# A change to a kernel

A Trainium2 kernel in Tile. Each change is traced through the code before it is run; then its result is given, and at the end why.

## The inputs

From the reference program:

~~~python
kernel_name = 'mk_perceiver_d2_seqx_r2_9aad09'
~~~

The reference program's inputs, by name, type and shape:

~~~text
x: float32 [16, 64, 512]
ctx_512: float32 [16, 1601, 256]
L0_xattn_Wq: float32 [512, 512]
L0_xattn_bq: float32 [512]
L0_xattn_Wk: float32 [256, 512]
L0_xattn_bk: float32 [512]
L0_xattn_Wv: float32 [256, 512]
L0_xattn_bv: float32 [512]
L0_xattn_Wo: float32 [512, 512]
L0_xattn_bo: float32 [512]
L0_attn_W_logA: float32 [16, 1, 32]
L0_attn_b_logA: float32 [16, 1]
L0_attn_W_XBC: float32 [16, 160, 32]
L0_attn_b_XBC: float32 [16, 160]
L0_attn_W_gate: float32 [16, 32, 32]
L0_attn_b_gate: float32 [16, 32]
L0_attn_W_out: float32 [512, 512]
L0_attn_b_out: float32 [512]
L0_ffn_router_w: float32 [16, 512]
L0_ffn_router_b: float32 [16]
L0_ffn_w1: float32 [2048, 512]
L0_ffn_b1: float32 [2048]
L0_ffn_w2: float32 [512, 2048]
L0_ffn_b2: float32 [512]
L1_xattn_Wq: float32 [512, 512]
L1_xattn_bq: float32 [512]
L1_xattn_Wk: float32 [256, 512]
L1_xattn_bk: float32 [512]
L1_xattn_Wv: float32 [256, 512]
L1_xattn_bv: float32 [512]
L1_attn_Wq: float32 [512, 64]
L1_attn_Wk: float32 [512, 64]
L1_attn_Wv: float32 [512, 512]
L1_ffn_w_gate: float32 [1536, 512]
L1_ffn_w_up: float32 [1536, 512]
L1_ffn_w_down: float32 [512, 1536]
~~~

## The kernel

This version passes the check below. Parts that the changes do not touch are left out, as marked.

~~~python
import math
from contextlib import ExitStack
import concourse.bass as bass
import concourse.tile as tile
from concourse import mybir
from concourse._compat import with_exitstack
from concourse.masks import make_identity
F32 = mybir.dt.float32
AF = mybir.ActivationFunctionType
ALU = mybir.AluOpType
AX = mybir.AxisListType
PSUM = bass.MemoryType.PSUM
P = 128
B, LQ, D = 16, 64, 512
NT = B * LQ
G = NT // P
LK, CD = 1601, 256
KC = (LK + P - 1) // P
KQ = ((0, 401), (401, 400), (801, 400), (1201, 400))
KB = ((0, 512), (512, 512), (1024, 512), (1536, 65))
NBLK, TOPK = 16, 4
FI = 1536
FC = FI // P
LN_EPS = 1e-5
NEG = -1.0e30
EARLY = 6
NORM0 = {18: (0,), 19: (1,), 20: (2,), 21: (3,), 30: (4, 5), 31: (6,)}
NPREP = 31
RND = 12582912.0
QMAX = 32767.0
C_BQ0, C_BK0, C_BB, C_BC, C_BG, C_B1, C_BQ1, C_BK1, NCOL = 0, 4, 8, 16, 24, 28, 44, 48, 52
R_BV0, R_BO0, R_BX, R_BOUT, R_B2, R_BV1, R_BA, R_RB, NROW = (
    0, 512, 1024, 1536, 2048, 2560, 3072, 3088, 3104)
def nkeys(c):
    return min(P, LK - c * P)
@with_exitstack
def perceiver_kernel(ctx: ExitStack, tc: tile.TileContext, x_d, ctxT_d, ctx_d, cols_d, rows_d,
# ... lines 38 to 41 left out
    def pool(stack, name, bufs=1, side="left", **kw):
        return stack.enter_context(
            tc.tile_pool(name=name, bufs=bufs, side=side, reuse_waits="tile", **kw))
    def mm(out, lhsT, rhs, start=True, stop=True):
        pe.matmul(out, lhsT=lhsT, rhs=rhs, start=start, stop=stop)
    turn = [0]
    def evac(out, in_):
        turn[0] += 1
        if turn[0] % 2:
            v.tensor_copy(out, in_)
        else:
            s.copy(out, in_)
    const = pool(ctx, "const")
    small = pool(ctx, "small", bufs=4)
    x = const.tile([P, G, D], F32, name="x", tag="x")
    cols = const.tile([P, NCOL], F32, name="cols", tag="cols")
    nc.sync.dma_start(out=cols, in_=cols_d)
    ident = const.tile([P, P], F32, name="ident", tag="ident")
    make_identity(nc, ident)
    eps = const.tile([P, 1], F32, name="eps", tag="eps")
    gp.memset(eps, LN_EPS)
    def col(at, n=1):
        return cols[:, at:at + n]
    early = ctx.enter_context(ExitStack())
    wpool = pool(early, "wpool", bufs=3, side="right")
    rpool = pool(early, "rpool", side="right")
    def load_w(name, src):
        n = src.shape[1]
        t = wpool.tile([P, n], F32, name=name, tag="w", padded_shape=[P, 2080])
        nc.sync.dma_start(out=t, in_=src)
        return t
    wkv0 = wpool.tile([P, 2048], F32, name="wkv0", tag="w", padded_shape=[P, 2080])
    nc.sync.dma_start(out=wkv0[:, :1024], in_=wkv0_d[:, :1024])
    rows = rpool.tile([P, NROW], F32, name="rows", tag="rows")
    def row(at, n=D):
        return rows[:, at:at + n]
    xnT = const.tile([P, 4, NT], F32, name="xnT", tag="xnT")
    lnp = pool(ctx, "lnp", bufs=2)
    st = const.tile([P, G, 6], F32, name="st", tag="st")
    mv = const.tile([P, G, 2], F32, name="mv", tag="mv")
    rstd = const.tile([P, G], F32, name="rstd", tag="rstd")
    def free(ins):
        return ins
    def ln_stats(g, pin=free):
        pin(v.bn_stats(st[:, g, :], x[:, g, :]))
        pin(v.bn_aggr(mv[:, g, :], st[:, g, :]))
    def ln_scale(g0, g1, pin=free):
        pin(s.activation(rstd[:, g0:g1], mv[:, g0:g1, 1], AF.Sqrt, bias=eps))
        pin(v.reciprocal(rstd[:, g0:g1], rstd[:, g0:g1]))
    def ln_norm(g, pin=free):
        xn = lnp.tile([P, D], F32, name="xn", tag="xn")
        pin(v.tensor_scalar(xn, x[:, g, :], mv[:, g, 0:1], rstd[:, g:g + 1],
                            ALU.subtract, ALU.mult))
        return xn
    def ln_transpose(g, xn, ps_pool, pin=free, dst=None, seen=None):
        ps = ps_pool.tile([P, 4, P], F32, name="ps", tag="mm")
        for c in range(4):
            pin(pe.transpose(ps[:, c, :], xn[:, c * P:(c + 1) * P], ident))
        dst = xnT if dst is None else dst
        pin(s.copy(dst[:, :, g * P:(g + 1) * P], ps))
        if seen is not None:
            seen(g, ps)
    def ln_out(g, ps_pool, **kw):
        ln_transpose(g, ln_norm(g), ps_pool, **kw)
    def add_rows(bias):
        for g in range(G):
            gp.tensor_tensor(x[:, g, :], x[:, g, :], bias, ALU.add)
    dram = pool(ctx, "dram", space=bass.MemoryType.DRAM)
    grid = [dram.tile([P, 512], F32, name=f"grid{n}", tag=f"grid{n}") for n in range(3 * FC)]
    pieces = ([wgate_d[f * P:(f + 1) * P, :] for f in range(FC)]
              + [wup_d[f * P:(f + 1) * P, :] for f in range(FC)]
              + [wdown_d[o * P:(o + 1) * P, k * 512:(k + 1) * 512]
                 for o in range(4) for k in range(3)])
    raw = {}
    def piece_load(n, prep):
        w = prep.tile([P, 16, 32], F32, name="w", tag="wraw")
        raw[n] = (w, prep.tile([P, 16], F32, name="wsc", tag="wsc"),
                  prep.tile([P, 16], F32, name="winv", tag="winv"))
        nc.sync.dma_start(out=w, in_=pieces[n].rearrange("p (b i) -> p b i", b=16))
    def piece_scale(n, pin=free):
        w, sc, inv = raw[n]
        pin(v.tensor_reduce(sc, w, AX.X, ALU.max, apply_absolute_value=True))
        pin(v.tensor_scalar(sc, sc, 1.0 / 7.0, 1e-12, ALU.mult, ALU.max))
        pin(v.reciprocal(inv, sc))
        pin(gp.tensor_tensor(w, w, inv.unsqueeze(2).to_broadcast([P, 16, 32]), ALU.mult))
    def piece_round(n, pin=free):
        w, sc, inv = raw.pop(n)
        pin(v.tensor_scalar(w, w, RND, RND, ALU.add, ALU.subtract))
        pin(gp.tensor_tensor(w, w, sc.unsqueeze(2).to_broadcast([P, 16, 32]), ALU.mult))
        nc.sync.dma_start(out=grid[n], in_=w.rearrange("p b i -> p (b i)"))
    with ExitStack() as st1:
        ctxp = pool(st1, "ctxp", bufs=2)
        qop = pool(st1, "qop")
        qo = xnT
        ctxT = {}
        def load_ctx(b):
            ctxT[b] = ctxp.tile([P, 2, LK], F32, name="ctxT", tag="ctxT")
            nc.sync.dma_start(out=ctxT[b], in_=ctxT_d[b].rearrange("(c p) k -> p c k", p=P))
        ones = qop.tile([P, P], F32, name="ones", tag="ones")
        gp.memset(ones, 1.0)
        ktp = pool(st1, "ktp", bufs=2)
        vp = pool(st1, "vp", bufs=2 * KC)
        ps_mm = pool(st1, "ps_mm", bufs=2, space=PSUM)
        pin = tc.keep_in_program_order
        def pmm(out, lhsT, rhs, start=True, stop=True):
            pin(pe.matmul(out, lhsT=lhsT, rhs=rhs, start=start, stop=stop))
        kts, vts, sts, rms, nms, accs, avs = {}, {}, {}, {}, {}, {}, {}
        def k_proj(u, i, z):
            b, c = u // 2, 2 * (u % 2) + i
            o, n = KQ[z]
            if z == 0:
                kts[u, i] = ktp.tile([P, LK], F32, name="kt", tag="kt")
            ps = ps_mm.tile([P, 512], F32, name="ps", tag="mm")
            for d in range(2):
                pmm(ps[:, :n], wkv0[:, 0, d, c * P:(c + 1) * P], ctxT[b][:, d, o:o + n],
                    d == 0, d == 1)
            pin(s.activation(kts[u, i][:, o:o + n], ps[:, :n], AF.Identity, bias=col(C_BK0 + c)))
        def v_proj(u, k):
            n = nkeys(k)
            b, e = u // 2, 256 * (u % 2)
            t = vts[u, k] = vp.tile([P, 256], F32, name="vt", tag="vt")
            ps = ps_mm.tile([P, 256], F32, name="ps", tag="mm")
            for i in range(2):
                pmm(ps[:n, :], ctxT[b][:, i, k * P:k * P + n], wkv0[:, 1, i, e:e + 256],
                    i == 0, i == 1)
            pin(v.tensor_tensor(t[:n, :], ps[:n, :], row(R_BV0 + e, 256)[:n, :], ALU.add))
        def flat(u):
            return sts[u]
        def by_head(t):
            return t.rearrange("p (r i j q) -> p r j i q", r=2, i=2, j=2)
        def scores(u, g):
            ks = range(4 * g, min(4 * g + 4, KC))
            m = nkeys(ks[-1])
            if g == 0:
                sts[u] = stp.tile([P, KC, 512], F32, name="st", tag="st")
            st = sts[u]
            sc = ps_sc.tile([P, 2, 4, 2 * P], F32, name="sc", tag="sc")
            for k in ks:
                for i in range(2):
                    for r in range(2):
                        rows_ = slice(64 * r, 64 * r + 64)
                        pmm(sc[:m, r, k - ks[0], i * P:(i + 1) * P],
                            kts[u, i][rows_, k * P:k * P + m], qds[u % 2][rows_, i, :])
            for r in range(2):
                pin(s.copy(st[:m, ks[0]:ks[-1] + 1, r * 256:(r + 1) * 256], sc[:m, r, 0:len(ks)]))
        def diagonal(u):
            b, c = u // 2, 2 * (u % 2)
            for j in range(4):
                r = slice(32 * j, 32 * j + 32)
                pin(gp.tensor_copy(qds[u % 2][r, :, (j % 2) * LQ:(j % 2 + 1) * LQ],
                                   qo[r, c:c + 2, b * LQ:(b + 1) * LQ]))
        def running_max(u, k):
            f = flat(u)
            if k == 2:
                rms[u] = mxp.tile([P, 2, 512], F32, name="rm", tag="rm")
                pin(v.tensor_tensor(rms[u], f[:, 0:2, :], f[:, 2:4, :], ALU.max))
            elif k + 1 < KC:
                pin(v.tensor_tensor(rms[u], rms[u], f[:, k:k + 2, :], ALU.max))
            else:
                m = nkeys(k)
                pin(v.tensor_tensor(rms[u][:m, 0], rms[u][:m, 0], f[:m, k, :], ALU.max))
        def maxima(u):
            ps = ps_mx.tile([P, 4, P], F32, name="mt", tag="mx")
            for j in range(4):
                pin(pe.transpose(ps[:, j, :], rms[u][:, 0, j * P:(j + 1) * P], ident))
            nms[u] = mxp.tile([P, 4], F32, name="nm", tag="nm", bufs=2)
            pin(v.tensor_reduce(nms[u], ps, AX.X, ALU.max, negate=True))
        def shift(u):
            nb = ps_mx.tile([P, 4, P], F32, name="nb", tag="mx")
            for j in range(4):
                pin(pe.transpose(nb[:, j, :], nms[u][:, j:j + 1].to_broadcast([P, P]), ident))
            nb = nb.rearrange("p j e -> p (j e)")
            f = flat(u)
            for k in range(0, KC, 2):
                n = min(2, KC - k)
                m = nkeys(k + n - 1)
                pin(v.tensor_tensor(f[:m, k:k + n, :], f[:m, k:k + n, :],
                                    nb[:m].unsqueeze(1).to_broadcast([m, n, 512]), ALU.add))
        def exps(u, k):
            n = min(2, KC - k)
            m = nkeys(k + n - 1)
            f = flat(u)
            pin(s.activation(f[:m, k:k + n, :], f[:m, k:k + n, :], AF.Exp))
            if u == 2 * B - 1:
                return
            if k == 2:
                accs[u] = mxp.tile([P, 2, 512], F32, name="acc", tag="acc")
                pin(gp.tensor_tensor(accs[u], f[:, 0:2, :], f[:, 2:4, :], ALU.add))
            elif 2 < k and n == 2:
                pin(gp.tensor_tensor(accs[u], accs[u], f[:, k:k + 2, :], ALU.add))
            elif n == 1:
                pin(gp.tensor_tensor(accs[u][:, 0], accs[u][:, 0], accs[u][:, 1], ALU.add))
                pin(gp.tensor_tensor(accs[u][:m, 0], accs[u][:m, 0], f[:m, k, :], ALU.add))
        def attend(u, i):
            st = sts[u]
            if i == 0:
                avs[u] = ps_av.tile([P, 2, 2, LQ], F32, name="av", tag="av")
            for k in range(KC):
                n = nkeys(k)
                for j in range(4):
                    e = (4 * i + j) * 32
                    pmm(avs[u][32 * j:32 * j + 32, 0, i, :], vts[u, k][:n, e:e + 32],
                        by_head(st[:n, k, :])[:, j // 2, j % 2, i, :], k == 0, k == KC - 1)
        def sum_up(u, parts):
            for z, (t, n) in enumerate(parts):
                for j in range(4):
                    pmm(avs[u][32 * j:32 * j + 32, 1, :, :], ones[:n, 0:32],
                        by_head(t[:n, :])[:, j // 2, j % 2, :, :], z == 0, z == len(parts) - 1)
        def divide(u):
            b, hf = u // 2, u % 2
            rs = mxp.tile([P, 2, LQ], F32, name="rs", tag="rs")
            pin(v.reciprocal(rs, avs[u][:, 1]))
            pin(v.tensor_tensor(qo[:, 2 * hf:2 * hf + 2, b * LQ:(b + 1) * LQ], avs[u][:, 0], rs,
                                ALU.mult))
        def project(g):
            po = ps_mm.tile([P, 512], F32, name="ps", tag="mm")
            for i in range(4):
                pmm(po, qo[:, i, g * P:(g + 1) * P], wo0[:, i, :], i == 0, i == 3)
            pin(v.tensor_tensor(x[:, g, :], x[:, g, :], po, ALU.add))
        U = 2 * B
        ctxT[0] = ctxp.tile([P, 2, LK], F32, name="ctxT", tag="ctxT")
        for z, (o, n) in enumerate(KQ):
            nc.sync.dma_start(out=ctxT[0][:, :, o:o + n], in_=ctxT_d[0, :, o:o + n].rearrange(
                "(c p) k -> p c k", p=P))
            if z == 0:
                for g in range(G):
                    nc.sync.dma_start(out=x[:, g, :], in_=x_d[g * P:(g + 1) * P, :])
        wq0 = load_w("wq0", wq0_d).rearrange("p (c e) -> p c e", c=4)
        nc.sync.dma_start(out=wkv0[:, 1024:], in_=wkv0_d[:, 1024:])
        nc.sync.dma_start(out=rows, in_=rows_d.partition_broadcast(P))
        wkv0 = wkv0.rearrange("p (k c e) -> p k c e", k=2, c=2)
        load_ctx(1)
        for z in range(4):
            for i in range(2):
                k_proj(0, i, z)
        with ExitStack() as stq:
            xtp = pool(stq, "xtp0")
            psq = pool(stq, "psq0", bufs=4, space=PSUM)
            xn0 = xtp.tile([P, 4, NT], F32, name="xn0", tag="xn0")
            for g in range(G):
                ln_stats(g)
            ln_scale(0, G)
            for g in range(G):
                ln_out(g, psq, dst=xn0)
            for h in range(2):
                for e in range(4):
                    ps = psq.tile([P, 512], F32, name="ps", tag="mm")
                    for c in range(4):
                        mm(ps, wq0[:, c, e * P:(e + 1) * P], xn0[:, c, h * 512:(h + 1) * 512],
                           c == 0, c == 3)
                    v.tensor_scalar(qo[:, e, h * 512:(h + 1) * 512], ps, col(C_BQ0 + e),
                                    1.0 / math.sqrt(32), ALU.add, ALU.mult)
        for k in range(EARLY):
            v_proj(0, k)
        wo0 = wpool.tile([P, 4, D], F32, name="wo0", tag="w", padded_shape=[P, 4, 520])
        for m in range(4):
            for r in range(2):
                j = 2 * (m % 2) + r
                nc.sync.dma_start(
                    out=wo0[32 * j:32 * j + 32, m // 2::2, :],
                    in_=wo0_d[32 * m:32 * m + 32].rearrange(
                        "p (g r e) -> p g r e", g=2, r=2)[:, :, r, :])
        stp = pool(st1, "stp", bufs=2)
        mxp = pool(st1, "mxp")
        prep = pool(st1, "prep1", bufs=2)
        qds = [mxp.tile([P, 2, P], F32, name="qd", tag=f"qd{i}") for i in range(2)]
        for t in qds:
            pin(gp.memset(t, 0.0))
        ps_sc = pool(st1, "ps_sc", space=PSUM)
        ps_av = pool(st1, "ps_av", space=PSUM)
        ps_mx = pool(st1, "ps_mx", space=PSUM)
        for u in range(U + 1):
            old, new = u >= 1, u < U
            k_at = iter(range(0, KC, 2))
            def next_exps(n):
                for _ in range(n if old else 0):
                    exps(u - 1, next(k_at))
            def next_k(i, z):
                if old and new:
                    k_proj(u, i, z)
            def next_v(*ks):
                for k in ks:
                    if old or k >= EARLY:
                        v_proj(u, k)
            if new:
                diagonal(u)
            if u < G:
                pin(gp.tensor_tensor(x[:, u, :], x[:, u, :], row(R_BO0), ALU.add))
            normed = [(g, ln_norm(g, pin)) for g in NORM0.get(u, ())]
            next_k(0, 0)
            if old:
                maxima(u - 1)
            next_k(0, 1)
            if old:
                shift(u - 1)
            next_k(0, 2)
            for g, xn in normed:
                ln_transpose(g, xn, ps_mm, pin)
            next_k(0, 3)
            for z in range(4):
                next_k(1, z)
                next_exps((1, 1, 0, 2)[z])
            if not new:
                next_exps(3)
                attend(u - 1, 0)
                attend(u - 1, 1)
                sum_up(u - 1, [(flat(u - 1)[:, k, :], nkeys(k)) for k in range(KC)])
                divide(u - 1)
                break
            if old and u <= NPREP:
                piece_round(u - 1, pin)
            if u < NPREP:
                piece_load(u, prep)
            next_v(0, 1)
            scores(u, 0)
            next_exps(2)
            next_v(2, 3)
            running_max(u, 2)
            next_v(4, 5)
            if u >= 2 and (u - 2) % 4 == 3:
                g = (u - 2) // 4
                project(g)
                ln_stats(g, pin)
                if g in (3, 6):
                    ln_scale(0 if g == 3 else 4, g + 1, pin)
            scores(u, 1)
            next_exps(1)
            next_v(6, 7)
            running_max(u, 4)
            next_v(8)
            running_max(u, 6)
            next_v(9)
            if u < NPREP:
                piece_scale(u, pin)
            if old:
                attend(u - 1, 0)
            scores(u, 2)
            next_v(10, 11)
            running_max(u, 8)
            next_v(12)
            running_max(u, 10)
            scores(u, 3)
            if u % 2 and u // 2 + 2 < B:
                load_ctx(u // 2 + 2)
            if old:
                attend(u - 1, 1)
                sum_up(u - 1, [(accs[u - 1][:, 0], P)])
            running_max(u, 12)
            pin(v.tensor_tensor(rms[u][:, 0], rms[u][:, 0], rms[u][:, 1], ALU.max))
            if old:
                divide(u - 1)
        project(G - 1)
        ln_stats(G - 1)
        ln_scale(G - 1, G)
        wm = load_w("wm", wm_d)
        wout = load_w("wout", wout_d).rearrange("p (c e) -> p c e", c=4)
    ffn0 = ctx.enter_context(ExitStack())
    w1p = pool(ffn0, "w1p", side="right")
    w1 = w1p.tile([P, 4, 2048], F32, name="w1", tag="w1")
    nc.sync.dma_start(out=w1, in_=w1_d.rearrange("p (c f) -> p c f", c=4))
    with ExitStack() as st2:
        big = pool(st2, "big2")
        upto = big.tile([P, LQ], F32, name="upto", tag="upto")
        later = big.tile([P, P], F32, name="later", tag="later")
        gp.memset(upto, 1.0)
        gp.memset(later, 1.0)
        for at in (0, 64):
            gp.affine_select(out=upto[at:at + 64], in_=upto[at:at + 64], pattern=[[1, LQ]],
                             compare_op=ALU.is_ge, fill=0.0, base=0, channel_multiplier=-1)
        gp.affine_select(out=later, in_=later, pattern=[[-1, P]], compare_op=ALU.is_gt,
                         fill=0.0, base=0, channel_multiplier=1)
        gp.memset(later[64:128, 0:64], 0.0)
        wXA = big.tile([P, 4, 132], F32, name="wXA", tag="wXA")
        nc.sync.dma_start(out=wXA[:, :, 0:128],
                          in_=wm_d[:, 0:512].rearrange("p (c e) -> p c e", c=4))
        nc.sync.dma_start(out=wXA[:, :, 128:132],
                          in_=wm_d[:, 2048:2064].rearrange("p (c e) -> p c e", c=4))
        wB = wm[:, 512:1024].rearrange("p (c e) -> p c e", c=4)
        wC = wm[:, 1024:1536].rearrange("p (c e) -> p c e", c=4)
        wG = wm[:, 1536:2048].rearrange("p (c e) -> p c e", c=4)
        gT = big.tile([P, 4, NT], F32, name="gT", tag="gT")
        X = big.tile([P, G, D], F32, name="X", tag="X")
        la = big.tile([P, G, 16], F32, name="la", tag="la")
        bcp = pool(st2, "bcp")
        tmp = pool(st2, "tmp2", bufs=2)
        ps2 = pool(st2, "ps2", bufs=2, space=PSUM)
        pw2 = pool(st2, "pw2", bufs=3, space=PSUM)
        def wide(name):
            return pw2.tile([P, 2, 512], F32, name=name, tag="wide")
        def make_x(g):
            t = slice(g * P, (g + 1) * P)
            ps = wide("pxa")
            for c in range(4):
                mm(ps[:, c // 2, (c % 2) * 132:(c % 2) * 132 + 132], xnT[:, c, t], wXA[:, c, :])
            pv = ps[:, :, 0:264].rearrange("p h (c e) -> p h c e", c=2)
            xb = tmp.tile([P, D], F32, name="xb", tag="xb")
            v.tensor_tensor(xb.rearrange("p (h c e) -> p h c e", h=2, c=2), pv[:, :, :, 0:128],
                            row(R_BX).rearrange("p (h c e) -> p h c e", h=2, c=2), ALU.add)
            s.activation(X[:, g, :], xb, AF.Silu)
            v.tensor_tensor(la[:, g, :].rearrange("p (h c e) -> p h c e", h=2, c=2),
                            pv[:, :, :, 128:132],
                            row(R_BA, 16).rearrange("p (h c e) -> p h c e", h=2, c=2), ALU.add)
        def make_gate(h):
            t = slice(h * 512, (h + 1) * 512)
            for c in range(4):
                ps = ps2.tile([P, 512], F32, name="ps", tag="mm")
                mm(ps, wG[:, c, :], xnT[:, c, t])
                v.tensor_scalar(gT[:, c, t], ps, col(C_BG + c), None, ALU.add)
        bcs = {}
        def make_bc(h):
            BT = bcp.tile([P, 8, 512], F32, name="BT", tag="BT")
            CT = bcp.tile([P, 8, 512], F32, name="CT", tag="CT")
            bcs[h] = BT, CT
            t = slice(h * 512, (h + 1) * 512)
            for c in range(4):
                for t_, w_, b_ in ((BT, wB, C_BB), (CT, wC, C_BC)):
                    ps = wide("pbc")
                    for r in range(2):
                        k = slice(64 * r, 64 * r + 64)
                        mm(ps[:, r, :], w_[k, c, :], xnT[k, c, t])
                    for r in range(2):
                        pair = 2 * c + r
                        s.activation(t_[:, pair, :], ps[:, r, :], AF.Silu, bias=col(b_ + pair))
        def front(g):
            BT, CT = bcs[g // 4]
            shape = [P, 2, 8, LQ]
            upto4 = upto.unsqueeze(1).unsqueeze(1).to_broadcast(shape)
            lah = la[:, g, :].rearrange("p (m r) -> p r m", r=2).unsqueeze(3).to_broadcast(shape)
            rt = tmp.tile(shape, F32, name="rt", tag="rt")
            gp.tensor_tensor(rt, upto4, lah, ALU.mult)
            pd = wide("pd")
            for r in range(2):
                mm(pd[:, r, :], later, rt[:, r].rearrange("p m i -> p (m i)"))
            pg = wide("pg")
            for m in range(8):
                for r in range(2):
                    k = slice(64 * r, 64 * r + 64)
                    for b in range(2):
                        at = (g % 4) * P + 64 * b
                        mm(pg[64 * b:64 * b + 64, r, m * LQ:(m + 1) * LQ],
                           BT[k, m, at:at + LQ], CT[k, m, at:at + LQ])
            ea = tmp.tile(shape, F32, name="ea", tag="ea")
            s.activation(ea.rearrange("p r m i -> p r (m i)"), pd, AF.Exp)
            mt = tmp.tile(shape, F32, name="mt", tag="mt")
            v.tensor_tensor(mt, pg.rearrange("p r (m i) -> p r m i", m=8), upto4, ALU.mult)
            v.tensor_tensor(mt, mt, ea, ALU.mult)
            return g, mt
        def back(g, mt):
            py = wide("py")
            pv = py[:, :, 0:256].rearrange("p b (c i) -> p b c i", c=4)
            for c in range(4):
                for b in range(2):
                    k = slice(64 * b, 64 * b + 64)
                    for j in range(4):
                        head = 4 * c + j
                        mm(pv[32 * j:32 * j + 32, b, c, :], X[k, g, head * 32:head * 32 + 32],
                           mt[k, head % 2, head // 2, :])
            gv = gT[:, :, g * P:(g + 1) * P].rearrange("p c (b i) -> p b c i", b=2)
            v.tensor_tensor(gv, gv, pv, ALU.mult)
            po = ps2.tile([P, 512], F32, name="ps", tag="mm")
# ... lines 502 to 533 left out
    def load_T(g):
        for b in (2 * g, 2 * g + 1) if g < G else ():
            cT[b] = (ctxb if g % 2 else ctxa).tile([P, 2, LK], F32, name="cT", tag="cT")
            nc.sync.dma_start(out=cT[b], in_=ctxT_d[b].rearrange("(c p) k -> p c k", p=P))
    with ExitStack() as st3:
        big = pool(st3, "big3")
        rw = big.tile([P, 4, NBLK], F32, name="rw", tag="rw")
        nc.sync.dma_start(out=rw, in_=rw_d.rearrange("p (c f) -> p c f", c=4))
        w2 = big.tile([P, NBLK, D], F32, name="w2", tag="w2")
# ... lines 543 to 545 left out
        before = big.tile([P, NBLK, NBLK], F32, name="before", tag="before")
# ... lines 547 to 549 left out
        rwz = big.tile([P, 4, 32], F32, name="rwz", tag="rwz")
        gp.memset(rwz, 0.0)
        gp.tensor_copy(rwz[:, :, :NBLK], rw)
        four = big.tile([P, 32], F32, name="four", tag="four")
        v.tensor_reduce(four, ident.rearrange("p (c i) -> p i c", c=4), AX.X, ALU.add)
        keepT = big.tile([NBLK, NT], F32, name="keepT", tag="keepT")
        kept = dram.tile([NBLK, NT], F32, name="kept", tag="kept")
# ... lines 557 to 564 left out
        lg = tmp.tile([P, G, NBLK], F32, name="lg", tag="lg", bufs=1)
        def route(q):
            pr = psr.tile([P, 512], F32, name="pr", tag="pr")
            for c in range(4):
                mm(pr[32 * c:32 * c + 32, :], rwz[:, c, :], xnT[:, c, q * 512:(q + 1) * 512])
            lp = tmp.tile([P, 512], F32, name="lp", tag="xn")
            s.copy(lp, pr)
            pr = psr.tile([P, 4, NBLK], F32, name="pl", tag="pr")
            for k in range(4):
# ... lines 574 to 580 left out
            gt = tmp.tile(shape, F32, name="gt", tag="gt", bufs=1)
            eq = tmp.tile(shape, F32, name="eq", tag="eq", bufs=1)
# ... lines 583 to 586 left out
            rank = tmp.tile([P, 4, NBLK], F32, name="rank", tag="rank", bufs=1)
            v.tensor_reduce(rank, gt, AX.X, ALU.add)
            v.tensor_scalar(rank, rank, TOPK - 0.5, None, ALU.is_lt)
            pr = psr.tile([NBLK, 4, P], F32, name="pt", tag="pr")
            for i in range(4):
                pe.transpose(pr[:, i, :], rank[:, i, :], ident)
            s.copy(keepT[:, q * 512:(q + 1) * 512], pr.rearrange("p a b -> p (a b)"))
            nc.sync.dma_start(out=kept[:, q * 512:(q + 1) * 512],
                              in_=keepT[:, q * 512:(q + 1) * 512])
        def load_mask(n):
            q, i = divmod(n, NBLK)
            if q < 2:
                masks[n] = mkp.tile([P, 2, 512], F32, name="mk", tag="mk")
                nc.sync.dma_start(
                    out=masks[n],
                    in_=kept[i:i + 2, q * 512:(q + 1) * 512].partition_broadcast(P))
# ... lines 603 to 605 left out
        for q in range(2):
            t = slice(q * 512, (q + 1) * 512)
            hT = hp.tile([P, NBLK, 512], F32, name="hT", tag="hT")
            for i in range(NBLK):
                ps = ps3.tile([P, 512], F32, name="ps", tag="mm")
# ... lines 611 to 622 left out
                if not q and i == 3:
                    route(1)
                if not q and 2 <= i < 2 + len(todo):
                    piece_load(todo[i - 2], prep)
                if not q and 3 <= i < 3 + len(todo):
                    piece_scale(todo[i - 3])
                if not q and 4 <= i < 4 + len(todo):
                    piece_round(todo[i - 4])
            if q:
# ... lines 632 to 634 left out
            for k in range(4):
                g = 4 * q + k
                po = ps3.tile([P, 512], F32, name="ps", tag="mm")
# ... lines 638 to 648 left out
    with ExitStack() as st4:
# ... lines 650 to 652 left out
        def load_N(g):
            full = (KC - 1) * P
            for b in (2 * g, 2 * g + 1) if g < G else ():
                cN[b] = ctxn.tile([P, KC, CD], F32, name="cN", tag="cN")
                nc.sync.dma_start(out=cN[b][:, :KC - 1, :],
                                  in_=ctx_d[b, :full].rearrange("(k p) c -> p k c", p=P))
                nc.sync.dma_start(out=cN[b][:LK - full, KC - 1, :], in_=ctx_d[b, full:])
        load_N(0)
        load_T(1)
# ... lines 662 to 665 left out
        qtT = qp.tile([P, 2, NT], F32, name="qtT", tag="qtT")
        qbk = qp.tile([P, G], F32, name="qbk", tag="qbk")
        def folded_q(h, ps_pool, mm):
            t = slice(h * 512, (h + 1) * 512)
            for c2 in range(2):
                ps = ps_pool.tile([P, 512], F32, name="ps", tag="mm")
                for c in range(4):
                    mm(ps, W[:, c, c2 * P:(c2 + 1) * P], xnT[:, c, t], c == 0, c == 3)
                s.activation(qtT[:, c2, t], ps, AF.Identity, bias=bias[:, c2:c2 + 1])
        with ExitStack() as stq:
# ... lines 676 to 678 left out
            wqT = xtp.tile([P, 4, D], F32, name="wqT", tag="wqT")
            W = wq1[:, :, 0:CD]
            for e in range(4):
                ps = psq.tile([P, 4, P], F32, name="ps", tag="mm")
# ... lines 683 to 685 left out
            for h in range(2):
                ps = psq.tile([P, 2, CD], F32, name="ps", tag="mm")
# ... lines 688 to 693 left out
            bias = qp.tile([P, 3], F32, name="bias", tag="bias")
            pb = psq.tile([P, 3], F32, name="pb", tag="mm")
# ... lines 696 to 701 left out
            wb = xtp.tile([P, D], F32, name="wb", tag="wb")
            ps = psq.tile([P, D], F32, name="ps", tag="mm")
            for e in range(4):
                mm(ps, col(C_BK1 + e).to_broadcast([P, P]), wqT[:, e, :], e == 0, e == 3)
            s.copy(wb, ps)
            folded_q(0, psq, mm)
            sums = xtp.tile([P, G + 1], F32, name="sums", tag="sums")
            v.tensor_reduce(sums[:, G:], wb, AX.X, ALU.add)
            for g in range(G):
                xw = xnp.tile([P, D], F32, name="xw", tag="xw")
# ... lines 712 to 721 left out
        ps_av = pool(st4, "ps_av4", space=PSUM)
        ps_mm = pool(st4, "ps_mm4", bufs=3, space=PSUM)
        es4, sm4, at4, us4 = {}, {}, {}, {}
        def scores4(g):
            sc = ps_sc.tile([P, 4 * 512], F32, name="sc", tag="sc")
            for o, n in KB:
                for c in range(2):
                    for r in range(2):
                        b = 2 * g + r
                        pmm(sc[64 * r:64 * r + 64, o:o + n], qtT[:, c, b * LQ:(b + 1) * LQ],
                            cT[b][:, c, o:o + n], c == 0, c == 1)
            top = small.tile([P, 1], F32, name="top", tag="top")
            v.tensor_reduce(top, sc[:, :LK], AX.X, ALU.max)
            sh = small.tile([P, 1], F32, name="sh", tag="sh")
            v.tensor_tensor(top, top, qbk[:, g:g + 1], ALU.add)
            v.tensor_tensor(sh, qbk[:, g:g + 1], top, ALU.subtract)
            es4[g] = ep4.tile([P, LK], F32, name="es", tag="es")
            sm4[g] = small.tile([P, 1], F32, name="sm", tag="sm")
            s.activation(es4[g], sc[:, :LK], AF.Exp, bias=sh, accum_out=sm4[g])
        def transpose4(g):
            at = at4[g] = atp4.tile([P, KC, P], F32, name="at", tag="at")
            for k0 in range(0, KC, 4):
                ks = range(k0, min(k0 + 4, KC))
                ps = ps_mm.tile([P, 4, P], F32, name="ps", tag="mm")
                for k in ks:
                    n = nkeys(k)
                    pin(pe.transpose(ps[:n, k - k0, :], es4[g][:, k * P:k * P + n], ident))
                n = nkeys(ks[-1]) if len(ks) == 1 else P
                evac(at[:n, k0:k0 + len(ks), :], ps[:n, :len(ks), :])
        def attend4(g):
            u = ps_av.tile([P, CD], F32, name="u", tag="u")
            for k in range(KC):
                n = nkeys(k)
                for r in range(2):
                    pmm(u[64 * r:64 * r + 64, :], at4[g][:n, k, 64 * r:64 * r + 64],
                        cN[2 * g + r][:n, k, :], k == 0, k == KC - 1)
            rs = small.tile([P, 1], F32, name="rs1", tag="rs1")
            v.reciprocal(rs, sm4[g])
            us4[g] = ep4.tile([P, CD], F32, name="us", tag="us", bufs=1)
            v.tensor_scalar(us4[g], u, rs, None, ALU.mult)
        def turn4(g):
            ps = ps_mm.tile([P, 2, P], F32, name="ps", tag="mm")
            for c in range(2):
                pin(pe.transpose(ps[:, c, :], us4[g][:, c * P:(c + 1) * P], ident))
            us4[g] = ep4.tile([P, 2, P], F32, name="uT", tag="uT", bufs=1)
            s.copy(us4[g], ps)
        def output4(g):
            po = ps_mm.tile([P, 512], F32, name="ps", tag="mm")
            for c in range(2):
                pmm(po, us4[g][:, c, :], wv1[:, c, :], c == 0, c == 1)
            v.tensor_tensor(x[:, g, :], x[:, g, :], po, ALU.add)
            ln_stats(g)
        scores4(0)
        folded_q(1, ps_mm, pmm)
        for g in range(G):
            if g + 1 < G:
# ... lines 778 to 788 left out
            if g >= 4:
                ln_out(g - 4, ps_mm, pin=pin)
        ln_scale(4, 7)
        turn4(G - 1)
        output4(G - 1)
        for g in (4, 5, 6):
            ln_out(g, ps_mm, pin=pin)
        ln_scale(G - 1, G)
    early.close()
    mx = const.tile([P, 5, 24], F32, name="mx", tag="mx")
    def absmax(i, k, in_):
        axis = AX.XY if len(in_.shape) == 3 else AX.X
        v.tensor_reduce(mx[:, i, k:k + 1], in_, axis, ALU.max, apply_absolute_value=True)
    wug = pool(ctx, "wug", side="right", bufs=2)
    wst = pool(ctx, "wst", side="right", bufs=4)
    wgT = wug.tile([P, 4, FI], F32, name="wgT", tag="wf")
    wuT = wug.tile([P, 4, FI], F32, name="wuT", tag="wf")
    def transposed_grid(n, dst, ps_pool, evac=evac):
        w = wst.tile([P, 512], F32, name="w", tag="wraw")
        nc.sync.dma_start(out=w, in_=grid[n])
        ps = ps_pool.tile([P, 4, P], F32, name="psw", tag="psw")
        for c in range(4):
            pe.transpose(ps[:, c, :], w[:, c * P:(c + 1) * P], ident)
        evac(dst, ps)
    with ExitStack() as st5:
        big = pool(st5, "big5")
        wqk = big.tile([P, 4, P], F32, name="wqk", tag="wqk")
        nc.sync.dma_start(out=wqk, in_=wqk_d.rearrange("p (c e) -> p c e", c=4))
        wv2 = big.tile([P, 4, D], F32, name="wv2", tag="wv2")
        nc.sync.dma_start(out=wv2, in_=wv2_d.rearrange("p (c e) -> p c e", c=4))
        mask5 = big.tile([P, P], F32, name="mask5", tag="mask5")
# ... lines 820 to 823 left out
        QT = big.tile([64, NT], F32, name="QT", tag="QT")
        KT = big.tile([64, NT], F32, name="KT", tag="KT")
        V = big.tile([P, G, D], F32, name="V", tag="V")
# ... lines 827 to 831 left out
        def next_jobs(n):
            for _ in range(n):
                transposed_grid(*jobs.pop(0), psw)
        eT5, rs5 = {}, {}
        def scores5(h):
            t = slice(h * 512, (h + 1) * 512)
            ps = ps5.tile([P, 512], F32, name="ps", tag="mm")
            for c in range(4):
                mm(ps, wqk[:, c, :], xnT[:, c, t], c == 0, c == 3)
            v.tensor_copy(QT[:, t], ps[0:64, :])
            s.copy(KT[:, t], ps[64:128, :])
            sc = ps5.tile([P, 4, P], F32, name="sc", tag="mm")
            for k in range(4):
                t = slice(h * 512 + k * P, h * 512 + (k + 1) * P)
                mm(sc[:, k, :], QT[:, t], KT[:, t])
            sm = tmp.tile([P, 4, P], F32, name="sm5", tag="sm5")
            v.tensor_tensor(sm, sc, mask5.unsqueeze(1).to_broadcast([P, 4, P]), ALU.add)
            nm = small.tile([P, 4], F32, name="nm5", tag="nm5")
            v.tensor_reduce(nm, sm, AX.X, ALU.max, negate=True)
            v.tensor_scalar(nm, nm, 0.125, None, ALU.mult)
            den = small.tile([P, 4], F32, name="den", tag="den")
# ... lines 853 to 855 left out
            rs5[h] = small.tile([P, 4], F32, name="rs5", tag="rs5")
            v.reciprocal(rs5[h], den)
            return sm
        def turn5(h, sm):
            ps = ps5.tile([P, 4, P], F32, name="ps", tag="mm")
            for k in range(4):
                pe.transpose(ps[:, k, :], sm[:, k, :], ident)
            eT5[h] = tmp.tile([P, 4, P], F32, name="eT", tag="eT")
            evac(eT5[h], ps)
        def values5(*gs):
            for g in gs:
                ps = ps5.tile([P, 512], F32, name="ps", tag="mm")
                for c in range(4):
                    mm(ps, xnT[:, c, g * P:(g + 1) * P], wv2[:, c, :], c == 0, c == 3)
                evac(V[:, g, :], ps)
                next_jobs(2)
        def attend5(*gs):
            for g in gs:
                h, k = divmod(g, 4)
                po = ps5.tile([P, 512], F32, name="ps", tag="mm")
                mm(po, eT5[h][:, k, :], V[:, g, :])
                v.scalar_tensor_tensor(x[:, g, :], po, rs5[h][:, k:k + 1], x[:, g, :], ALU.mult,
                                       ALU.add)
                ln_stats(g)
        def norm6(g, ps_pool):
            ln_out(g, ps_pool, seen=lambda g, ps: absmax(0, g, ps))
# ... lines 882 to 905 left out
    with ExitStack() as st6:
        big = pool(st6, "big6")
        gate = big.tile([P, FC, NT], F32, name="gate", tag="gate")
        up = big.tile([P, FC, NT], F32, name="up", tag="up")
        rnd = big.tile([P, 1], F32, name="rnd", tag="rnd")
        neg = big.tile([P, 1], F32, name="neg", tag="neg")
# ... lines 912 to 915 left out
        def grid_of(i, n, unit=None):
            m = small.tile([P, 1], F32, name="qm", tag="qm")
            v.tensor_reduce(m, mx[:, i, :n], AX.X, ALU.max)
            pm = psc.tile([P, P], F32, name="pm", tag="pm")
            pe.transpose(pm, m.to_broadcast([P, P]), ident)
            a = small.tile([P, 1], F32, name="qa", tag="qa")
            v.tensor_reduce(a, pm, AX.X, ALU.max)
            st = small.tile([P, 1], F32, name="qs", tag=f"qs{i}", bufs=1)
            inv = small.tile([P, 1], F32, name="qi", tag=f"qi{i}", bufs=1)
            if unit is not None:
                v.tensor_tensor(a, a, unit, ALU.mult)
            v.tensor_scalar(st, a, 1.0 / QMAX, 1e-12, ALU.mult, ALU.max)
            v.reciprocal(inv, st)
            if unit is not None:
                v.tensor_tensor(inv, inv, unit, ALU.mult)
            return st, inv
        with ExitStack() as sta:
            ps6 = pool(sta, "ps6", bufs=5, space=PSUM)
            psw = pool(sta, "psw6", bufs=2, space=PSUM)
            for g in range(4, G):
                norm6(g, ps6)
                for _ in range(2):
                    transposed_grid(*jobs.pop(0), psw, s.copy)
            sx, ix = grid_of(0, G)
            for h in range(2):
# ... lines 941 to 944 left out
            def products(i, w_, dst, f):
                for h in range(2):
                    ps = ps6.tile([P, 512], F32, name="ps", tag="mm")
                    for c in range(4):
                        mm(ps, w_[:, c, f * P:(f + 1) * P],
                           xnT[:, c, h * 512:(h + 1) * 512], c == 0, c == 3)
                    s.copy(dst[:, f, h * 512:(h + 1) * 512], ps)
                    absmax(i, 2 * f + h, ps)
            def silu(f):
                gt = gate[:, f, :]
                s.activation(gt, gt, AF.Identity, bias=rnd, scale=ig)
                v.tensor_scalar(gt, gt, RND, None, ALU.subtract)
                sm = tmp.tile([P, NT], F32, name="sm", tag="sm")
                s.activation(sm, gt, AF.Sigmoid, scale=sg)
                v.tensor_scalar(sm, sm, 65535.0 / 65536.0, RND / 65536.0, ALU.min, ALU.add)
                v.scalar_tensor_tensor(gt, sm, RND / 65536.0, gt, ALU.subtract, ALU.mult)
                absmax(3, f, gt)
            def down_weights(f, ps_pool, evac):
                o, k = divmod(f, 3)
                transposed_grid(2 * FC + f, wdT[:, 4 * k:4 * k + 4, o * P:(o + 1) * P], ps_pool,
                                evac)
# ... lines 966 to 968 left out
            wdT = wug.tile([P, FC, D], F32, name="wdT", tag="wf")
            for f in range(FC):
                products(2, wuT, up, f)
                for k in range((4 * f + 2) // 3, min((4 * f + 6) // 3, FC)):
                    silu(k)
                if f < 4:
# ... lines 975 to 981 left out
            both = small.tile([P, 1], F32, name="both", tag="both")
            v.tensor_tensor(both, sp, su, ALU.mult)
            for f in range(FC):
                s.activation(up[:, f, :], up[:, f, :], AF.Identity, bias=rnd, scale=iu)
                if f >= 4:
                    down_weights(f, psw, s.copy)
                if f % 3 == 1:
                    s.activation(up[:, f, :], up[:, f, :], AF.Identity, bias=neg)
# ... lines 990 to 999 left out
        def result(g, po):
            ot = tmp.tile([P, D], F32, name="ot", tag="ot")
            v.scalar_tensor_tensor(ot, po, so, x[:, g, :], ALU.mult, ALU.add)
            nc.sync.dma_start(out=out_d[g * P:(g + 1) * P, :], in_=ot)
        pos = [pd6.tile([P, D], F32, name="po", tag="po") for _ in range(G - 1)]
# ... lines 1005 to 1010 left out
        last = psc.tile([P, D], F32, name="po", tag="pm")
        for f in range(FC):
            mm(last, gate[:, f, (G - 1) * P:], wdT[:, f, :], f == 0, f == FC - 1)
        for g in range(G - 1):
            result(g, pos[g])
        result(G - 1, last)
def _layouts(a):
    import numpy as np
    def rows_p(w):
        n = w.shape[0] // P
        return w.reshape(n, P, -1).transpose(1, 0, 2).reshape(P, -1)
    def cols_p(b):
        return b.reshape(-1, P).T
    def pairs_p(b):
        return b.reshape(8, P).T
    W = a["L0_attn_W_XBC"]
    bX = a["L0_attn_b_XBC"]
    def block_diagonal(w, width):
        out = np.zeros((4, 32, 4, width), w.dtype)
        o = w.shape[1]
        for j in range(4):
            at = (j * o) % width
            out[j, :, :, at:at + o] = w[j::4].transpose(2, 0, 1)
        return out.reshape(P, 4 * width)
# ... lines 1035 to 1069 left out
def kernel(**inputs):
# ... lines 1071 to 1077 left out
    for name, a in _layouts({k: _np.asarray(t) for k, t in inputs.items()}).items():
        arrays[f"in_{name}_dram"] = a
        args.append(nc.dram_tensor(f"in_{name}_dram", a.shape, _mybir.dt.from_np(a.dtype),
                                   kind="ExternalInput").ap())
    args.append(nc.dram_tensor("out_0_dram", (NT, D), F32, kind="ExternalOutput").ap())
# ... lines 1083 to 1087 left out
~~~

## The check

Each version is built for the chip and then run in the instruction-level simulator with its race detector on. The run must end, and the outputs must be finite and agree with the reference within bounds. A version can fail by a data race, a semaphore race, a deadlock, NaN or inf, wrong values, a read of memory that it has not written, or a refusal by the build. The simulator fills memory that was never written with NaN and refuses most reads of bytes that still belong to an earlier tile. Tile gives a tile its slot at its first write; tiles of one tag take their slots in the order in which the code first writes them, while other ready work may be reordered; a deadlock over slots is found when the kernel is built.

## Change 1, to the kernel above

~~~diff
--- before.py
+++ after.py
@@ -170,20 +170,31 @@
         def by_head(t):
             return t.rearrange("p (r i j q) -> p r j i q", r=2, i=2, j=2)
         def scores(u, g):
-            ks = range(4 * g, min(4 * g + 4, KC))
-            m = nkeys(ks[-1])
+            ks = range(4 * g, 4 * g + 4)
+            last = KC - 1
             if g == 0:
                 sts[u] = stp.tile([P, KC, 512], F32, name="st", tag="st")
             st = sts[u]
             sc = ps_sc.tile([P, 2, 4, 2 * P], F32, name="sc", tag="sc")
-            for k in ks:
+            def one_chunk(out, k):
+                n = nkeys(k)
                 for i in range(2):
                     for r in range(2):
                         rows_ = slice(64 * r, 64 * r + 64)
-                        pmm(sc[:m, r, k - ks[0], i * P:(i + 1) * P],
-                            kts[u, i][rows_, k * P:k * P + m], qds[u % 2][rows_, i, :])
+                        pmm(out[r][:n, i * P:(i + 1) * P],
+                            kts[u, i][rows_, k * P:k * P + n], qds[u % 2][rows_, i, :])
+            for k in ks:
+                one_chunk([sc[:, r, k - ks[0], :] for r in range(2)], k)
+            if last == ks[-1] + 1:
+                tail = [ps_mx.tile([P, 2 * P], F32, name="scl", tag="mx"),
+                        ps_mm.tile([P, 2 * P], F32, name="scl", tag="mm")]
+                one_chunk(tail, last)
             for r in range(2):
-                pin(s.copy(st[:m, ks[0]:ks[-1] + 1, r * 256:(r + 1) * 256], sc[:m, r, 0:len(ks)]))
+                pin(s.copy(st[:, ks[0]:ks[-1] + 1, r * 256:(r + 1) * 256], sc[:, r]))
+            if last == ks[-1] + 1:
+                n = nkeys(last)
+                for r in range(2):
+                    pin(s.copy(st[:n, last, r * 256:(r + 1) * 256], tail[r][:n]))
         def diagonal(u):
             b, c = u // 2, 2 * (u % 2)
             for j in range(4):
@@ -355,9 +366,8 @@
             next_v(0, 1)
             scores(u, 0)
             next_exps(2)
-            next_v(2, 3)
+            next_v(2, 3, 4, 5)
             running_max(u, 2)
-            next_v(4, 5)
             if u >= 2 and (u - 2) % 4 == 3:
                 g = (u - 2) // 4
                 project(g)
@@ -366,28 +376,24 @@
                     ln_scale(0 if g == 3 else 4, g + 1, pin)
             scores(u, 1)
             next_exps(1)
-            next_v(6, 7)
+            next_v(6, 7, 8, 9)
             running_max(u, 4)
-            next_v(8)
             running_max(u, 6)
-            next_v(9)
             if u < NPREP:
                 piece_scale(u, pin)
+            scores(u, 2)
             if old:
                 attend(u - 1, 0)
-            scores(u, 2)
+                attend(u - 1, 1)
+                sum_up(u - 1, [(accs[u - 1][:, 0], P)])
+            running_max(u, 8)
+            running_max(u, 10)
             next_v(10, 11)
-            running_max(u, 8)
+            running_max(u, 12)
+            pin(v.tensor_tensor(rms[u][:, 0], rms[u][:, 0], rms[u][:, 1], ALU.max))
             next_v(12)
-            running_max(u, 10)
-            scores(u, 3)
             if u % 2 and u // 2 + 2 < B:
                 load_ctx(u // 2 + 2)
-            if old:
-                attend(u - 1, 1)
-                sum_up(u - 1, [(accs[u - 1][:, 0], P)])
-            running_max(u, 12)
-            pin(v.tensor_tensor(rms[u][:, 0], rms[u][:, 0], rms[u][:, 1], ALU.max))
             if old:
                 divide(u - 1)
         project(G - 1)
~~~

### Trace

1. The diff, hunk by hunk.
- Hunk 1, `scores`: `ks` is always four chunks. `one_chunk` holds the matmuls. When `last == ks[-1] + 1`, chunk 12 goes into two new PSUM tiles of shape [P, 256], one from `ps_mx` with tag "mx" and one from `ps_mm` with tag "mm". The `sc` copies cover all 128 partitions, and two new ScalarE copies fill `st[:n, last, ...]`.
- Hunk 2: `next_v(2, 3, 4, 5)` stands before `running_max(u, 2)`. It touches tags "vt" (26 slots) and "mm" (2 slots).
- Hunk 3: `next_v(6, 7, 8, 9)` is merged, and `scores(u, 3)` is removed. `scores(u, 2)` moves before `attend(u - 1, 0)`. `attend(u - 1, 1)`, `sum_up` and the `running_max` calls move above `next_v(10, 11)` and `next_v(12)`.

2. Indices. KC = (1601 + 127) // 128 = 13, last = 12 and nkeys(12) = 1601 − 1536 = 65. For g = 0, 1, 2, `ks[-1] + 1` is 4, 8, 12, so the tail runs at g = 2 only. Chunks 0 to 11 have 128 keys, so every partition of `sc` that `sc[:, r]` copies was written. The tail reads `kts[u, i][rows_, 1536:1601]`, inside LK. It writes `[:65, i*128:(i+1)*128]` for i = 0, 1, and the copy reads `tail[r][:65]`, which is all written. `st[:65, 12, :]` receives both halves, as `scores(u, 3)` supplied them before. The readers of chunk 12 (`running_max`, `shift`, `exps`, `attend` and, in the closing trip, `sum_up`) use `[:m]` or `[:n]` with 65.

3. Can the two row tiles of the tail write one bank? The Trainium skill, page "PSUM — Partial Sum Buffer", states that different PE row tiles may not access one bank at the same time. Rows 0 to 63 (r = 0) write the "mx" tile and rows 64 to 127 (r = 1) write the "mm" tile. These are two live tiles, each padded to its own bank. Within one tile both matmuls come from the same row tile and write disjoint columns, each with start and stop set. The second start clears bits and leaves data, and nothing accumulates. The output is fp32 in PSUM at partition 0, and ScalarE may read PSUM, so the operands are legal.

4. PSUM space. `sc` is 2·4·256·4 = 8192 bytes, 4 banks. `ps_mm` holds 2 banks, `ps_av` 1 and `ps_mx` 1, which makes 8. The new tiles are 1024 bytes under tags already sized at 2048 bytes, so the total stays at 8 banks.

5. Can tag "mx" (one slot) deadlock? In trip u the first writes come in the order `mt` (maxima of u−1), `nb` (shift of u−1), `scl`, then `mt` of trip u+1. `nb` is released after the VectorE adds in `shift`. Those stand early in the trip and depend only on earlier code, such as the PE transposes issued before the tail. `scl` is released by the ScalarE copy in the same call. At u = 0 `scl` is the first tile of the tag. Every release depends on earlier code only, so no cycle forms.

6. Tag "mm" (two slots). The tail tile follows the `ps` tiles of `v_proj(u, 8)` and `v_proj(u, 9)`. It takes the slot of k = 8, freed by that call's VectorE add, which stands earlier in program order. `v_proj(u, 10)` takes the slot of k = 9, and `v_proj(u, 11)` takes the tail's slot, freed by the tail copy inside `scores(u, 2)`. The wait always points backward.

7. Tag "vt", `bufs=2 * KC` = 26. Trip u writes 13 tiles. The tiles of u−1 live until `attend(u - 1, 1)` in trip u, and the tiles of u−2 were released in trip u−1. At most 13 + 13 = 26 are live. After the change only k = 0 to 9 of trip u precede the attends, so 23 are live there. At u = 0, k = 0 to 5 come from the EARLY loop and `k >= EARLY` gives 6 to 12; at u = 31 and the closing trip u = 32 the counts are the same or smaller.

8. Are the exponentials finished before the earlier `attend(u - 1, 1)` and `sum_up`? `next_exps` gives 1 + 1 + 0 + 2 = 4 calls in the z loop, then 2, then 1, which makes 7: k = 0, 2, …, 12. The last call stands after `scores(u, 1)` and writes `accs[u-1][:, 0]` with both final adds. The attends and `sum_up` come after it in code, so they read finished data. `accs` has one slot; the next one is written in trip u+1, after `sum_up(u - 1)`.

9. Running maximum. `running_max(u, 2)` reads chunks 0 to 3 after `scores(u, 0)`. Calls 4 and 6 read chunks 4 to 7 after `scores(u, 1)`. Calls 8 and 10 read chunks 8 to 11, and call 12 reads `f[:65, 12, :]`, all after `scores(u, 2)`, which now writes them. The fold `rms[u][:, 0] = max(rms[u][:, 0], rms[u][:, 1])` still follows call 12. The result covers the same elements as before.

10. Tag "av" (one slot) and pinned order. `attend(u - 1, 0)` first writes `avs[u-1]`, which needs `divide(u - 2)` from the end of trip u−1; that is earlier. `divide(u - 1)` still follows `sum_up`. On VectorE it stands after the adds of `v_proj(u, 10..12)`, whose matmuls follow the attends on PE and wait for nothing from `divide`. In the shared bank, `sum_up` starts a group in each quadrant after both attend groups have ended, the same sequence as before, so no open sum loses its bits.

11. Tags "kt", "ctxT" and "sc". `kts[u, i]` is last read in `scores(u, 2)`, before `k_proj(u + 1, ...)` needs the slot. `load_ctx(u // 2 + 2)` at odd u needs the slot of `ctxT[u // 2]`, last read by `v_proj(u, 12)`, which stands directly above it. At u = 1 it loads batch 2 over batch 0, and at u = 27 batch 15; at u = 29 the test `16 < 16` fails. `sc` is now allocated three times a trip, each released by its two copies. The removed `scores(u, 3)` takes with it only one `sc` allocation and its waits.

12. `project(g)` at u = 5 reads `qo` columns written by `divide(0..3)`, the last at the end of trip 4, which precedes it. `qds[u % 2]` is rewritten by `diagonal(u + 2)`, after its last read in the tail.

13. The bodies left out (`_layouts`, `back`, `kernel`, `route`, `scores5`) hold no deciding line.

14. No fault was found in the printed lines. The riskiest new access is the pair of concurrent row-tile writes of chunk 12. It is closed by the `tail = [ps_mx.tile(...), ps_mm.tile(...)]` lines, which place the two halves in separate banks. The forecast is that the version passes.

Verdict before the run: it passes the check (chance of passing: 88 in 100).

### Result

The version passed the check. It also gave the right result on a Trainium2 chip.

## Why change 1 passed

A near version failed with a data race:

~~~text
PsumBankConflict: PSUM bank conflict (core 0): PE WRITE(scl_488) and the earlier PE WRITE(scl_488) both use PSUM bank 7, partitions 0-31, and nothing orders them: the earlier instruction is PE instruction #149 and engine PE is only synchronized with PE instructions through #128. PSUM collision: two Tensor Engine matmuls from different row tiles (stationary operands at SBUF partitions 0 and 64, tiling mode 64x128) write the same PSUM bank quadrant (partitions 0-64 and 0-64) without ordering. The PE array runs different row tiles of one tiling mode concurrently; on trn2 this is NRT error 1004 (PSUM_COLLISION) at 4 or more fp32 columns per matmul and silently wrong sums at 1-2 columns.
[cut]
~~~

From that version to this one:

~~~diff
--- before.py
+++ after.py
@@ -182,16 +182,18 @@
                     for r in range(2):
                         rows_ = slice(64 * r, 64 * r + 64)
-                        pmm(out[:n, r, i * P:(i + 1) * P],
+                        pmm(out[r][:n, i * P:(i + 1) * P],
                             kts[u, i][rows_, k * P:k * P + n], qds[u % 2][rows_, i, :])
             for k in ks:
-                one_chunk(sc[:, :, k - ks[0], :], k)
+                one_chunk([sc[:, r, k - ks[0], :] for r in range(2)], k)
             if last == ks[-1] + 1:
-                tail = ps_mx.tile([P, 2, 2 * P], F32, name="scl", tag="mx")
+                tail = [ps_mx.tile([P, 2 * P], F32, name="scl", tag="mx"),
+                        ps_mm.tile([P, 2 * P], F32, name="scl", tag="mm")]
                 one_chunk(tail, last)
             for r in range(2):
                 pin(s.copy(st[:, ks[0]:ks[-1] + 1, r * 256:(r + 1) * 256], sc[:, r]))
             if last == ks[-1] + 1:
-                pin(s.copy(st[:nkeys(last), last, :],
-                           tail[:nkeys(last)].rearrange("p r e -> p (r e)")))
+                n = nkeys(last)
+                for r in range(2):
+                    pin(s.copy(st[:n, last, r * 256:(r + 1) * 256], tail[r][:n]))
         def diagonal(u):
             b, c = u // 2, 2 * (u % 2)
~~~

The riskiest place is the new tail for chunk 12 in `scores`. Its matmuls take `kts[u, i][rows_, ...]` with `rows_ = slice(64 * r, 64 * r + 64)`, so r = 0 and r = 1 are different PE row tiles. The deciding rule comes from the Trainium skill, page "PSUM — Partial Sum Buffer": different row tiles may not write one bank at the same time, and software must keep them apart. The message states the same rule.

In the near version, `tail = ps_mx.tile([P, 2, 2 * P], ...)` is 2·256·4 = 2048 bytes, exactly one bank. Both `out[:n, r, ...]` halves fell into it, which matches two writes of `scl_488` in bank 7 from stationary operands at partitions 0 and 64, both on partitions 0-64, the 65 keys of chunk 12. The `pin` order did not separate them.

This version writes `out[r]`, with `tail` split into an "mx" tile and an "mm" tile from two pools, so each row tile has its own bank. In `sc`, each r spans 4·256·4 = 4096 bytes, two banks, which protects the same matmuls in the passing kernel. No chip run of the near version is shown; at 128 columns per matmul the message predicts error 1004.

The trace in hindsight. Step 3 decided it: it named the two row tiles and closed the risk with the separate "mx" and "mm" tiles, the lines in which the near version differs. One detail of step 1 is false: `running_max(u, 12)` does not move above `next_v(10, 11)`; it stands between that call and `next_v(12)`. The slip does not touch the verdict. The trace did not check that the two r halves of `sc` lie in separate banks; they do, at 4096 bytes each. Steps 5, 6 and 10 assumed the slot and pinned orders form no cycle, and step 4 assumed eight banks fit; the successful build settles both. No step rested on left-out lines.

To carry over. When a change gives matmuls from different PE row tiles (stationary operands at partitions 0 and 64) a new PSUM destination, compute its bytes per row-tile slice and check that each row tile lands in its own 2 KiB bank. Program order on PE does not keep two row tiles of one tiling mode apart.
